# A change to a kernel

A Trainium2 kernel in raw Bass. Each change is traced through the code before it is run; then its result is given, and at the end why.

## The inputs

From the reference program:

~~~python
kernel_name = 'mk_adj_preln_d4_adj_r2_2770e9'
~~~

The reference program's inputs, by name, type and shape:

~~~text
x: float32 [16, 512, 128]
adj: float32 [512, 512]
L0_gnn_alpha_train: float32 [512]
L0_gnn_w: float32 [128, 128]
L0_gnn_d: float32 [128]
L0_gnn_fc_in_w: float32 [128, 128]
L0_gnn_fc_in_b: float32 [128]
L1_gnn_W1: float32 [128, 128]
L1_gnn_b1: float32 [128]
L1_gnn_W2: float32 [128, 128]
L1_gnn_b2: float32 [128]
L2_gnn_W1: float32 [256, 128]
L2_gnn_b1: float32 [256]
L2_gnn_g1: float32 [256]
L2_gnn_be1: float32 [256]
L2_gnn_W2: float32 [128, 256]
L2_gnn_b2: float32 [128]
L2_gnn_g2: float32 [128]
L2_gnn_be2: float32 [128]
L3_gnn_Wg0: float32 [128, 128]
L3_gnn_bg0: float32 [128]
L3_gnn_Wg1: float32 [128, 128]
L3_gnn_bg1: float32 [128]
L3_gnn_Wih: float32 [4, 512, 128]
L3_gnn_Whh: float32 [4, 512, 128]
L3_gnn_bih: float32 [4, 512]
L3_gnn_bhh: float32 [4, 512]
~~~

## The kernel

This version passes the check below. Parts that the changes do not touch are left out, as marked.

~~~python
from contextlib import ExitStack, contextmanager
import numpy as np
import concourse.bass as bass
from concourse import mybir
F32 = mybir.dt.float32
U32 = mybir.dt.uint32
ALU = mybir.AluOpType
ACT = mybir.ActivationFunctionType
AX = mybir.AxisListType
ds = bass.ds
P = 128
NB = 16
N = 512
KB = N // P
D = 128
EULER = 8
DT = 1.0 / EULER
HID2 = 256
LOCAL = 7
LEVELS = 9
TOP = LOCAL
NEWTON = 8
# ... lines 23 to 28 left out
PANEL = 16
PANELS = N // PANEL
NS = 2 * PANEL
QUAD = 32
QUADS = P // QUAD
ROW = P + NS + 1
HEAT = ((512, 512),) * KB
# ... lines 36 to 38 left out
UNITS = sum(NB // nbt // 2 * p for p, nbt, _ in LSTM_PLAN)
# ... lines 40 to 43 left out
def gates_before(p):
    return sum(NB // nbt // 2 * gates_upto(q) for q, nbt, _ in LSTM_PLAN if q < p)
def parts_before(p):
    return sum(NB // nbt // 2 * 4 * (q - 1) for q, nbt, _ in LSTM_PLAN if q < p)
TILES = 8 + 4 * EULER
def tile_of(t):
    g, r = divmod(t, TILES)
# ... lines 51 to 75 stand in the diff
    return {TOP: (2, 2), TOP + 1: (1, 4)}.get(lv, (KB, 1))
COLS = {}
def _pack(name, n):
    COLS[name] = (sum(c for _, c in COLS.values()), n)
for _name, _n in (("alpha", KB), ("d", 1), ("fcb", 1), ("b1", 1), ("l2b1", 2), ("l2g1", 2), ("l2be1", 2),
                  ("l2b2", 1), ("l2g2", 1), ("l2be2", 1), ("bih", SKIPS * 4), ("bhh", SKIPS * 4)):
    _pack(_name, _n)
NCOLS = sum(c for _, c in COLS.values())
class Chain:
    def __init__(self, eng, sem):
        self.eng, self.sem, self.n = eng, sem, 0
    def go(self, ins):
        ins.then_inc(self.sem, 1)
        self.n += 1
# ... lines 90 to 110 left out
def build(nc, t, out):
    with ExitStack() as ctx:
# ... lines 113 to 116 left out
        X = sb("X", [P, NB, KB, D])
        H = sb("H", [P, NB, KB, D])
        C = sb("C", [P, NB * N])
# ... lines 120 to 122 left out
        A = WK[:, 0:KB, :]
# ... lines 124 to 126 left out
        eye = sb("eye", [P, KB, N + 1])
        LT = sb("LT", [P, KB, N])
# ... lines 129 to 132 left out
        ones = sb("ones", [P, P])
# ... lines 134 to 136 left out
        x0T = sb("x0T", [P, 4, N])
        G = sb("G", [P, EULER, D])
        cols = sb("cols", [P, NCOLS])
        rows = sb("rows", [P, 4, D])
# ... lines 141 to 144 left out
        lnc = sb("lnc", [P, 4, NB * KB])
        xcol = sb("xcol", [P, 4])
        tsc = sb("tsc", [P, 16])
        SO = sb("SO", [P, KB, NS])
# ... lines 149 to 163 left out
        WT = [sb(f"WT{u}", [P, KB, D])[:, :, :] for u in range(2)]
        rsrow = sb("rsrow", [P, N])
        bn = sb("bn", [P, 16])
        ps = ctx.enter_context(nc.psum_tensor("ps", [P, 8, 512], F32))
# ... lines 168 to 170 left out
        DO, RR, TT, LE = (big(Hf, k) for k in range(4))
        VV, DG_, MM, XT_ = (big(C[:, :], k) for k in range(4))
        z2row, zrow = DG_[:, 2, :], DG_[:, 3, :]
        VTs = XT_[:, 2, :]
        SIT, SOT = VV[0:NS, 0, :], VV[0:NS, 1, :]
        AS = C[:, KB * N:KB * N + KB * QUADS * ROW].rearrange("p (b q c) -> p b q c", b=KB, q=QUADS)
        SI = AS[:, :, :, P:ROW]
# ... lines 178 to 184 left out
        drow, erow_s = DO[:, 2, :], DO[:, 3, :]
# ... lines 186 to 191 left out
        B0 = A.rearrange("p k (b d) -> p (k b d)", d=D).rearrange("p (b k d) -> p b k d", b=4, k=KB)
        B1 = XT_.rearrange("p k (b d) -> p (k b d)", d=D).rearrange("p (b k d) -> p b k d", b=4, k=KB)
        ST = x0T[:, :, :].rearrange("p q n -> p (q n)")[:, 0:9 * (D + 1)].rearrange("p (k e) -> p k e", k=9)
        DTI = x0T[:, 3, N - D:N]
        w_of = WT
        def r_row(k):
            return (urow, qrow)[k // 4][0:1, (k % 4) * D:(k % 4 + 1) * D]
        def state(k):
            return B1 if k % 2 == 0 else B0
        wcol = {k: cols[:, o:o + n] for k, (o, n) in COLS.items()}
        W = {n: wts[:, k, :] for k, n in enumerate(
            ("fcT", "wT", "W1", "W2", "l2W1a", "l2W1b", "l2W2a", "l2W2b", "Wg0", "Wg1", "fc", "M2"))}
        ident = same[:, 0, :]
# ... lines 205 to 226 left out
        S = {n: sem(n) for n in names}
# ... lines 228 to 244 left out
        table = lnst[:, :, :].rearrange("p a b -> p (a b)")
# ... lines 246 to 266 left out
        def flat(tile):
# ... lines 268 to 272 left out
        def big_of(f, lv, n=1):
# ... lines 274 to 277 left out
        def row_grid(f, lv):
# ... lines 279 to 281 left out
            return f[:, 0:N].rearrange("p (a t) -> p a t", a=a).unsqueeze(2).broadcast_to([P, a, r, width(lv)])
        def col_grid(c, lv):
            a, r = shape(lv)
            return c.rearrange("p (a r) -> p a r", a=a).unsqueeze(3).broadcast_to([P, a, r, width(lv)])
        def seats(lv):
            return min(width(lv), P)
        def to_rows(dst, c, lv, eng):
            n, wr = c.shape[1], seats(lv)
            return eng(dst[:, 0:n * wr].rearrange("p (c t) -> p c t", t=wr), mods(lv).unsqueeze(1).broadcast_to([P, n, wr]),
                       c.unsqueeze(2).broadcast_to([P, n, wr]), ALU.mult)
        def members(lv):
            return ones[:] if width(lv) >= P else same[:, lv + 1, :]
# ... lines 294 to 296 left out
        def _(sp):
            for dst, src in ((A, t["adj"]), (adjT[:], t["adjT"]), (eye[:], t["eye"]), (below, t["below"]),
                             (cols[:], t["cols"]), (wts[:, 0:11, :], t["wts"]), (rows[:], t["rows"]),
                             (same[:], t["same"]), (seat[:], t["seat"])):
                sp.dma_start(dst, src).then_inc(S["loaded"], 16)
            for q in range(3):
                a, b = (0, 6, 11, 16)[q], (0, 6, 11, 16)[q + 1]
                sp.dma_start(X[:, a:b], t["x"][:, a:b]).then_inc(S["loaded"], 16)
            sp.wait_ge(S["ln_in"], 2)
            sp.dma_start(table[:, 0:NEED], t["dc"]).then_inc(S["dc_loaded"], 16)
# ... lines 307 to 309 left out
            for b in range(0, NB, 4):
                sp.wait_ge(S["out_ready"], b + 4)
                sp.dma_start(out[:, b:b + 4], X[:, b:b + 4]).then_inc(S["stored"], 16)
            sp.wait_ge(S["stored"], 16 * 4)
        @block.tensor
        def _(pe):
            mm = nc.tensor.matmul
            def turn(dst, src):
                return nc.tensor.transpose(dst, src, ident)
            pe.wait_ge(S["loaded"], 16 * LOADS)
            pe.wait_ge(S["ones_ready"], 1)
            for k in range(KB):
                m = mm(ps[:, 0, :], ones[:], adjT[:, k, :], start=(k == 0), stop=(k == KB - 1))
            m.then_inc(S["pre_row"], 1)
            for k in range(2):
                pe.wait_ge(S["pre_diag"], k + 1)
                mm(ps[:, 1 + k, :], ones[:], (qrow, urow)[k][:], start=True, stop=True).then_inc(S["pre_row2"], 1)
            pe.wait_ge(S["pre_diag"], 3)
# ... lines 328 to 401 stand in the diff
                for b in range(k, KB):
                    for q in range(QUADS):
                        mm(ps[q * QUAD:(q + 1) * QUAD, 0, 0:c + n],
                           SI[:, b, 0, 2 * j:2 * j + 1].broadcast_to([P, QUAD]), AS[:, b, q, k * QUAD:P + n],
                           start=(b == k), stop=(b == KB - 1), skip_group_check=True)
# ... lines 407 to 425 stand in the diff
                for b in range(k, KB):
# ... lines 427 to 433 stand in the diff
                    reflect(r, r % PANEL, r // P)
                if p < PANELS - 1:
                    panel_update(p)
            pe.wait_ge(S["x_ready"], N - 1)
            pe.wait_ge(S["e_ready"], N - 1)
            mm(ps[:, 1, QUAD:QUAD + NS - 1], spread(E, KB - 1, 1), SI[:, KB - 1, 0, 0:NS - 1],
# ... lines 440 to 451 stand in the diff
                src = MMf[:, 2 * N:3 * N] if w < P else VVf
                bl = max(w // P, 1)
                for jb in range(KB):
                    for q in range(bl):
                        n = jb * bl + q if lv <= TOP else q * KB + jb
                        o = n * P + (2 * N if lv <= TOP else 0)
                        m = turn(ps[:, o // N, o % N:o % N + P], src[:, (jb * bl + q) * P:(jb * bl + q + 1) * P])
# ... lines 459 to 476 left out
            def merge(lv):
# ... lines 478 to 484 left out
                    vectors_turned(lv - 1)
                    vectors_update(lv - 1)
                if lv < LEVELS - 1:
                    pe.wait_ge(S["fl_in"], lv + 1)
                    pe.wait_ge(S["mu_ready"], NEWTON * lv + 1)
# ... lines 490 to 498 stand in the diff
            m.then_inc(S["es_ps"], 1)
            for lv in range(LEVELS):
                merge(lv)
            vectors_turned(LEVELS - 1)
            pe.wait_ge(S["vt_sb"], LEVELS)
            pe.wait_ge(S["qn_sb"], LEVELS - 1)
# ... lines 505 to 528 left out
            for q in reversed(range(KB)):
                c = slice(q * P, (q + 1) * P)
                n = KB - 1 - q
                for b in range(KB):
                    m = turn(ps[:, 7, b * P:(b + 1) * P], V[:, b, c])
# ... lines 534 to 553 left out
            with pe.Fori(0, NB // 2) as i:
# ... lines 555 to 560 left out
                for s in range(2):
                    pe.wait_ge(S["agg_sb"], 2 * i + s + 1)
                    mm(ps[:, 4 * s + 1, :], W["W1"], AG[:, s, :], start=True, stop=True).then_inc(S["h1_ps"], 1)
# ... lines 564 to 641 left out
            for p, nbt, nw in LSTM_PLAN:
# ... lines 643 to 647 left out
                for i in range(turns):
                    for k in range(p):
                        n = i * p + (base + k)
                        done = i * gates_upto(p) + (gates_before(p) + gates_upto(k))
                        for s in range(2):
                            if done > 0:
                                pe.wait_ge(gate_sb[s], done)
# ... lines 655 to 665 left out
            with pe.Fori(0, NB // 2) as i:
                for s in range(2):
                    pe.wait_ge(S["st4"], 2 * i + s + 1)
                    for nb in range(KB):
                        m = turn(ps[:, 4 * s, nb * P:(nb + 1) * P], HS[:, s, nb * P:(nb + 1) * P])
# ... lines 671 to 673 left out
        def _(pool):
# ... lines 675 to 683 left out
            g_ = nc.gpsimd
            pool.wait_ge(S["loaded"], 16 * LOADS)
            g_.memset(x0T[:, :, :], 0.0).then_inc(S["table_in"], 1)
            g_.tensor_copy(E[:, :, 1:2], eye[:, :, 1:2]).then_inc(S["e_ready"], 1)
            for b in range(KB):
                step(g_.memset(QT[:, b, :], 0.0))
                m = g_.tensor_copy(QT[:, b, b * P:(b + 1) * P], ident)
                if b < KB - 1:
                    go(m)
                else:
                    m.then_inc(S["qt_zero"], 1)
            for p in range(PANELS):
                for r in panel_rows(p):
                    k, j, c = r // P, r % PANEL, (r + 1) % 2
# ... lines 698 to 703 stand in the diff
                if s2 is None:
                    step(g_.tensor_scalar(dst, a, s1, None, o1))
                else:
                    step(g_.tensor_scalar(dst, a, s1, s2, o1, o2))
            def merge(lv):
# ... lines 709 to 711 left out
                if lv > 0 and w // 2 < P:
# ... lines 713 to 716 left out
                    g_.tensor_tensor(MM[:, 2, :].rearrange("p (b n t) -> p b n t", b=KB, n=n),
                                     VVf[:, 0:KB * h].rearrange("p (b t) -> p b t", b=KB).unsqueeze(2).broadcast_to([P, KB, n, h]),
                                     same[:, lv, :].rearrange("p (n t) -> p n t", n=n).unsqueeze(1).broadcast_to([P, KB, n, h]),
                                     ALU.mult).then_inc(S["vx_ready"], 1)
                if lv < LEVELS - 1:
# ... lines 722 to 725 left out
                    to_rows(MMf, FR8, lv, g_.tensor_tensor).then_inc(S["fl_in"], 1)
# ... lines 727 to 741 left out
                g_.tensor_tensor(cn["sk"], a, cn["kept"], ALU.mult).then_inc(S["sign_out"], 1)
                for it in range(NEWTON):
                    mu, mu2 = MU[it % 2], MU[(it + 1) % 2]
                    pool.wait_ge(S["mu_ready"], NEWTON * lv + it + 1)
                    if it == 0:
                        scaled(K8[:, 0:4], cn["right"], 2e-5, ALU.mult, 1.0 - 1e-5, ALU.add)
                        scaled(K8[:, 4:8], cn["right"], 2e-5, ALU.mult, -1.0 - 1e-5, ALU.add)
                        g_.tensor_tensor(grid(LEf, lv), grid(LEf, lv), col_grid(cn["gap4"], lv), ALU.mult).then_inc(S["le_ready"], 1)
# ... lines 750 to 752 left out
                    product(Q6[:, 4:6, :], DND.rearrange("p (s c) -> p s c", s=2), mu.unsqueeze(1).broadcast_to([P, 2, KB]), ALU.subtract)
                    product(Q6[:, 1, :], Q6[:, 4, :], Q6[:, 5, :], ALU.add)
                    g_.tensor_tensor(Q6[:, 3, :], Q6[:, 4, :], Q6[:, 5, :], ALU.mult).then_inc(S["pq_ready"], 1)
                    g_.tensor_tensor(PM8.rearrange("p (s c) -> p s c", s=2), mu.unsqueeze(1).broadcast_to([P, 2, KB]),
                                     signs.rearrange("p (s c) -> p s c", s=2), ALU.mult).then_inc(S["pm_ready"], 1)
                    pool.wait_ge(S["lo_ready"], NEWTON * lv + it + 1)
# ... lines 759 to 780 stand in the diff
            pool.wait_ge(S["ut_sb"], 1)
            stage(S["st1"], S["agg_ps"])
            pool.wait_ge(S["ln_out"], 2 * NB)
            stage(S["st2"], S["c_agg_ps"])
            pool.wait_ge(S["ln_out"], 3 * NB)
# ... lines 786 to 794 left out
        def _(act):
            fn = nc.scalar.activation
            def ln_root(k):
                act.wait_ge(S["ln_in"], 2 * k + 1)
                fn(lnc[:, 1, :], lnc[:, 0, :], ACT.Sqrt).then_inc(S["ln_root"], 1)
            def ln(k):
                ln_root(k)
                act.wait_ge(S["ln_in"], 2 * k + 2)
                for b in range(NB):
                    for nb in range(KB):
                        c = b * KB + nb
                        m = fn(H[:, b, nb, :], X[:, b, nb, :], ACT.Relu, bias=lnc[:, 3, c:c + 1],
                               scale=lnc[:, 2, c:c + 1])
# ... lines 808 to 812 left out
            def table_fill():
                act.wait_ge(S["table_in"], 1)
                fn(ST[:, 0, 0:D], W["fc"], ACT.Copy)
                fn(DTI, ident, ACT.Copy, scale=DT)
                fn(ST[:, 0, D:D + 1], wcol["fcb"], ACT.Copy).then_inc(S["table_sb"], 1)
            def table_evict(t):
                act.wait_ge(S["table_ps"], t + 1)
                for a in range((t + 1) // 3 + 1):
                    k0, k1 = 3 * a, min(3 * a + 3, t + 2)
                    m = fn(ST[:, k0:k1, :].rearrange("p k e -> p (k e)"), ps[:, 4 + a, 0:(k1 - k0) * (D + 1)], ACT.Copy)
                m.then_inc(S["table_sb"], 1)
            def table_out():
                act.wait_ge(S["table_ps"], EULER + 1)
                fn(G[:, :, :].rearrange("p k e -> p (k e)"), ps[:, 4:6, :].rearrange("p a e -> p (a e)"), ACT.Copy)
# ... lines 827 to 852 stand in the diff
                    return
                if k == EULER and j == 0 and g > 0:
                    act.wait_ge(S["x_added"], KB * g)
                fn(state(k)[:, :, j, :], ps[:, 4 + t % 4, :].rearrange("p (b d) -> p b d", b=4), ACT.Copy)\
                    .then_inc(S["eu_sb"], 1)
            def reflect(r, j, k):
                act.wait_ge(S["norm_ready"], r)
                fn(tsc[:, 1:2], tsc[:, 2:3], ACT.Sqrt).then_inc(S["root_ready"], 1)
                act.wait_ge(S["u_ready"], r)
                fn(sz[:, k:KB].unsqueeze(2), SI[:, k:KB, 0, 2 * j + 1:2 * j + 2], ACT.Copy, scale=tsc[:, 8:9])
                fn(SO[:, k:KB, 2 * j + 1:2 * j + 2], SI[:, k:KB, 0, 2 * j:2 * j + 1], ACT.Copy, scale=tsc[:, 8:9])                    .then_inc(S["scaled"], 1)
# ... lines 864 to 869 stand in the diff
                    reflect(r, r % PANEL, r // P)
# ... lines 871 to 883 stand in the diff
                if lv < TOP:
                    fn(MM[:, 3, :], ps[:, 2, :], ACT.Copy).then_inc(S["vt_sb"], 1)
                elif lv == TOP:
                    fn(MM[:, 2:4, :], ps[:, 2:4, :], ACT.Copy).then_inc(S["vt_sb"], 1)
                else:
                    fn(MM[:, :, :], ps[:, 0:4, :], ACT.Copy).then_inc(S["vt_sb"], 1)
            def vectors_update(lv):
                act.wait_ge(S["qn_ps"], lv + 1)
                if lv < TOP:
                    blocks16 = flat(QT[:, :, :]).rearrange("p (b n) -> p b n", n=P)[:, 0:16:5, :]
                    fn(blocks16, ps[:, 3, :].rearrange("p (b n) -> p b n", n=P), ACT.Copy).then_inc(S["qn_sb"], 1)
                else:
                    for a in range(2):
                        m = fn(QT[:, 2 * a:2 * a + 2, a * 2 * P:(a + 1) * 2 * P], ps[:, 2 + a, :].rearrange("p (r n) -> p r n", r=2), ACT.Copy)
                    m.then_inc(S["qn_sb"], 1)
            def merge(lv):
# ... lines 900 to 903 left out
                fn(zrow[:, 0:n], ps[:, 1, 0:n], ACT.Copy)
                fn(z2row[:, 0:n], ps[:, 1, 0:n], ACT.Square).then_inc(S["z2_sb"], 1)
                if lv > 0:
                    vectors_update(lv - 1)
                for it in range(NEWTON):
                    act.wait_ge(S["a_ready"], lv * NEWTON + it + 1)
# ... lines 910 to 917 stand in the diff
            fn(roots[:, :, 4:8], roots[:, :, 0:4], ACT.Sqrt).then_inc(S["tables_ready"], 1)
            for lv in range(LEVELS):
                merge(lv)
            vectors_turned(LEVELS - 1)
            act.wait_ge(S["u_ps"], 1)
            fn(U[:, :, :], ps[:, 0:4, :], ACT.Copy).then_inc(S["z_ready"], 1)
            act.wait_ge(S["x_added"], 4 * KB)
            with act.Fori(0, LOCAL) as l:
                act.wait_ge(S["y_ps"], l + 1)
                fn(XT_[:, 0:2, :], ps[:, 5:7, :], ACT.Copy).then_inc(S["y_sb"], 1)
            for n in range(KB):
                act.wait_ge(S["vtr_ps"], n + 1)
                fn(VTs, ps[:, 7, :], ACT.Copy).then_inc(S["vtr_sb"], 1)
                act.wait_ge(S["wy_ps"], n + 1)
                fn(urow[:], ps[:, 4, :], ACT.Copy).then_inc(S["wy_sb"], 1)
                act.wait_ge(S["w_ps"], n + 1)
                fn(qrow[:], ps[:, 5, :], ACT.Copy).then_inc(S["w_sb"], 1)
            act.wait_ge(S["ut_ps"], 1)
            fn(UT[:, :, :], ps[:, 0:4, :], ACT.Copy).then_inc(S["ut_sb"], 1)
            ln(1)
            with act.Fori(0, NB // 2) as i:
                for s in range(2):
                    act.wait_ge(S["agg_ps"], i * 2 + s + 1)
                    fn(AG[:, s, :], ps[:, 4 * s, :], ACT.Copy).then_inc(S["agg_sb"], 1)
                for s in range(2):
                    act.wait_ge(S["h1_ps"], i * 2 + s + 1)
                    fn(HR[:, s, :], ps[:, 4 * s + 1, :], ACT.Relu, bias=wcol["b1"]).then_inc(S["h1_sb"], 1)
            ln(2)
            with act.Fori(0, NB // 2) as i:
                for s in range(2):
                    act.wait_ge(S["c_agg_ps"], i * 2 + s + 1)
                    fn(Ct[:, ds(i * 2 + s, 1), :].rearrange("p o n -> p (o n)"), ps[:, 4 * s, :], ACT.Copy)\
# ... lines 950 to 953 left out
            with act.Fori(0, NB // 2) as i:
                for s in range(2):
                    act.wait_ge(S["d_y_ps"], i * 2 + s + 1)
                    for h in range(2):
                        fn(RL[:, 2 * s + h, :], ps[:, 4 * s + h, :], ACT.Relu, bias=bn[:, 8 + h:9 + h],
                           scale=bn[:, 6 + h:7 + h]).then_inc(S["d_r_sb"], 1)
# ... lines 960 to 962 left out
            with act.Fori(0, NB // 2) as i:
                for s in range(2):
                    fn(RL[:, s, :], H[:, ds(i * 2 + s, 1), :, :].rearrange("p o k d -> p (o k d)"), ACT.Identity,
                       bias=bn[:, 5:6], scale=bn[:, 4:5]).then_inc(S["e_sb"], 1)
                act.wait_ge(S["e_ps"], i * 2 + 2)
            ln(3)
            with act.Fori(0, NB // 2) as i:
                for s in range(2):
                    act.wait_ge(S["g_agg_ps"], i * 2 + s + 1)
                    fn(RL[:, s, :], ps[:, 4 * s, :], ACT.Copy).then_inc(S["g_agg_sb"], 1)
                for s in range(2):
                    act.wait_ge(S["g_h_ps"], i * 2 + s + 1)
                    fn(HS2[:, s, :], ps[:, 4 * s + 1, :], ACT.Relu).then_inc(S["g_h_sb"], 1)
                for s in range(2):
                    act.wait_ge(S["g_agg2_ps"], i * 2 + s + 1)
                    fn(RL[:, 2 + s, :], ps[:, 4 * s + 2, :], ACT.Copy).then_inc(S["g_agg2_sb"], 1)
# ... lines 979 to 984 left out
            for p, nbt, nw in LSTM_PLAN:
                turns, M = NB // nbt // 2, nbt * nw
                for i in range(turns):
                    for k in range(p):
                        n = i * p + (base + k)
                        done = i * gates_upto(p) + (gates_before(p) + gates_upto(k))
                        for s in range(2):
                            for j, q in enumerate(gate_order(k)):
                                act.wait_ge(gate_ps[s], done + (j + 1))
                                if k == 0 and q == 3:
                                    act.wait_ge(hid_ready[s], n)
                                fn(gates[s][:, q, 0:M], ps[:, 4 * s + q, 0:M], ACT.Tanh if q == 2 else ACT.Sigmoid,
                                   bias=lbias[:, 4 * (p - 1) + q:4 * (p - 1) + q + 1]).then_inc(gate_sb[s], 1)
# ... lines 998 to 1001 left out
        def _(dve):
# ... lines 1003 to 1009 left out
            def ln(k):
# ... lines 1011 to 1016 left out
                ts_(lnc[:, 0, :], lnmv[:, :, 1], EPS, None, ALU.add).then_inc(S["ln_in"], 1)
                dve.wait_ge(S["ln_root"], k + 1)
                inv_root(lnc[:, 2, :], lnc[:, 0, :], lnc[:, 1, :], lnc[:, 3, :])
                stt(lnc[:, 3, :], lnmv[:, :, 0], -1.0, lnc[:, 2, :], ALU.mult, ALU.mult).then_inc(S["ln_in"], 1)
# ... lines 1021 to 1026 left out
            v.memset(ones[:], 1.0).then_inc(S["ones_ready"], 1)
# ... lines 1028 to 1045 left out
            def diagonal(dst, col):
                for b in range(KB):
                    m = ts_(dst[:, b * P:(b + 1) * P], ident, col[:, b:b + 1], None, ALU.mult)
# ... lines 1049 to 1060 left out
            for b in range(KB):
                for q in range(QUADS):
                    go(stt(AS[:, b, q, 0:P].rearrange("p (c t) -> p c t", t=QUAD), blocks_of(eye[:, b, 0:N])[:, q], sm[:, 6, b:b + 1],
                           blocks_of(A[:, b, :])[:, q], ALU.mult, ALU.add))
            step(tt(ahT[:, :, :], adjT[:, :, :], eye[:, :, 0:N], ALU.add))
# ... lines 1066 to 1071 left out
            step(tt(LT[:, :, :], adjT[:, :, :], eye[:, :, 0:N], ALU.subtract))
            dve.wait_ge(S["pre_row2"], 3)
            for b in range(KB):
                go(tt(LT[:, b, :], LT[:, b, :], ps[:, 3, :], ALU.mult))
            step(ts_(xcol[:, 0:1], wcol["d"], 0.0, 1.0, ALU.max, ALU.min))
            ts_(urow[:, 0:D], W["wT"], xcol[:, 0:1], None, ALU.mult).then_inc(S["m2_in"], 1)
            dve.wait_ge(S["m2_ps"], 1)
            step(ts_(W["M2"], ident, 1.0 - DT, None, ALU.mult))
            step(stt(W["M2"], ps[:, 4, 0:D], DT, W["M2"], ALU.mult, ALU.add))
# ... lines 1081 to 1087 left out
            go(v.memset(SI, 0.0))
            go(v.memset(SO[:], 0.0))
            ch.wait()
            go(v.tensor_reduce(pick[:], ident.rearrange("p (q t) -> p t q", t=QUAD), AX.X, ALU.add))
            step(tt(SI[:, :, :, 2], four(a_column(0, 0)), below[:, :, 0:1].broadcast_to([P, KB, QUADS]), ALU.mult))
# ... lines 1093 to 1099 stand in the diff
                nv, nb, n, c = len(vecs), KB - k, 2 * j, (KB - k) * QUAD
                out = TMP[:, 0:nv * nb * n].rearrange("p (v b c) -> p v b c", v=nv, b=nb)
                so = SO[:, k:KB, 0:n].unsqueeze(1).broadcast_to([P, nv, nb, n])
                co = ps[:, vecs[0]:vecs[-1] + 1, c:c + n].unsqueeze(2).broadcast_to([P, nv, nb, n])
                return out, tt(out, so, co, ALU.mult)
            def reduced(out, vecs, k):
                nv, nb = len(vecs), KB - k
                return v.tensor_reduce(WG[:, 0:nv * nb].rearrange("p (v b) -> p v b", v=nv), out, AX.X, ALU.add)
            def reflect(p, r, j, k, prev):
                nb, c, last = KB - k, (KB - k) * QUAD, j == PANEL - 1 and p < PANELS - 1
                x, z, u4, z4, next4 = SI[:, k:KB, 0, 2 * j], SI[:, k:KB, 0, 2 * j + 1], *(SI[:, k:KB, :, 2 * j + n] for n in range(3))
                e, a, mask = column(E, k, r % 2), a_column(k, r), column(below, k, r)
                y, g, xb, yb, szv = yv[:, k:KB], gv[:, k:KB], xm[:, k:KB], ymn[:, k:KB], sz[:, k:KB]
# ... lines 1113 to 1163 left out
                m = stt(next4, four(xb), cc, four(yb), ALU.mult, ALU.add)
                if last:
# ... lines 1166 to 1169 left out
                go(ts_(drow[:, r:r + 1], xy, nu, nu, ALU.mult, ALU.mult))
# ... lines 1171 to 1174 left out
                m = stt(column(SO, k, 2 * j), x, k2, szv, ALU.mult, ALU.add)
                if last:
# ... lines 1177 to 1179 left out
            def a_block(b, k):
                return AS[:, b, :, k * QUAD:P].rearrange("p q (c t) -> p q c t", t=QUAD)
            def panel_update(p):
                k = (p + 1) * PANEL // P
                dve.wait_ge(S["sit_ps"], p + 1)
# ... lines 1185 to 1191 stand in the diff
                    m = tt(a_block(b, k), a_block(b, k), blocks_of(ps[:, b, k * P:N]), ALU.add)
                    if b == KB - 1:
                        m.then_inc(S["x_ready"], 1)
                    else:
                        go(m)
# ... lines 1197 to 1211 left out
            go(ts_(erow_s[:, N - 2:N - 1], ps[:, 1, QUAD + NS - 2:QUAD + NS - 1], -1.0, None, ALU.mult))
            dve.wait_ge(S["dots_ps"], N - 1)
            go(v.tensor_copy(drow[:, N - 1:N], ps[:, 3, 0:1]))
# ... lines 1215 to 1217 left out
            go(tt(TT[:, 0, :].rearrange("p (b n) -> p b n", b=KB), erow_s.rearrange("p (b n) -> p b n", b=KB),
                  ident.unsqueeze(1).broadcast_to([P, KB, P]), ALU.mult))
            step(tt(drow, drow, aerow, ALU.subtract))
            v.tensor_reduce(small("t2"), TT[:, 0, :].rearrange("p (b n) -> p b n", b=KB), AX.X, ALU.add).then_inc(S["es_in"], 1)
            step(tt(drow[:, 1:N], drow[:, 1:N], aerow[:, 0:N - 1], ALU.subtract))
            step(tt(TT[:, 1, :].rearrange("p (b n) -> p b n", b=KB), drow.rearrange("p (b n) -> p b n", b=KB),
                    ident.unsqueeze(1).broadcast_to([P, KB, P]), ALU.mult))
            step(v.tensor_reduce(small("D"), TT[:, 1, :].rearrange("p (b n) -> p b n", b=KB), AX.X, ALU.add))
            dve.wait_ge(S["dc_loaded"], 16)
            to_rows(DGf, small("D"), 0, tt).then_inc(S["rhs_ready"], 1)
            for a in range(2):
                m = P + a * 2 * P
                go(v.tensor_copy(es[:, 4 * TOP + 2 * a:4 * TOP + 2 * a + 2], erow_s[:, m - 1:m].broadcast_to([P, 2])))
            go(v.tensor_copy(es[:, 4 * TOP + 4:4 * TOP + 8], erow_s[:, N // 2 - 1:N // 2].broadcast_to([P, KB])))
# ... lines 1232 to 1236 left out
            es9 = es.rearrange("p (l c) -> p l c", l=LEVELS)
            step(stt(gaps, es, -1.0, es, ALU.mult, ALU.max))
            v.tensor_copy(roots[:, :, 0:4], gaps.rearrange("p (l c) -> p l c", l=LEVELS)).then_inc(S["tables_ready"], 1)
# ... lines 1240 to 1251 left out
            def merge(lv):
# ... lines 1253 to 1259 left out
                def total(name, f):
# ... lines 1261 to 1267 left out
                D_, Ds, gap, o = cn["D"], cn["Ds"], gaps[:, 4 * lv:4 * lv + 4], cn["Ds"]
# ... lines 1269 to 1315 left out
                if lv < TOP - 1:
                    step(tt(grid(TTf, lv), grid(RRf, lv), col_grid(cn["ub"], lv), ALU.is_equal))
                    step(tt(grid(TTf, lv), grid(TTf, lv), zs, ALU.mult))
                    v.tensor_reduce(cn["zn"], big_of(TTf, lv).rearrange("p (c t) -> p c t", t=w), AX.X, ALU.add).then_inc(S["sign_in"], 1)
# ... lines 1320 to 1346 left out
                dve.wait_ge(S["mu_ready"], NEWTON * lv + 1)
# ... lines 1348 to 1352 left out
                for it in range(NEWTON):
# ... lines 1354 to 1390 left out
                    dve.wait_ge(S["sqrt_ready"], lv * (NEWTON + 1) + it + 1)
# ... lines 1392 to 1401 left out
                    if it < NEWTON - 1:
                        m.then_inc(S["mu_ready"], 1)
                        dve.wait_ge(S["mu_ready"], NEWTON * lv + it + 2)
# ... lines 1405 to 1425 left out
                dve.wait_ge(S["sqrt_ready"], (lv + 1) * (NEWTON + 1))
# ... lines 1427 to 1456 left out
            v.tensor_copy(tsc[:, 14:15], ones[:, 0:1]).then_inc(S["tri_done"], 1)
# ... lines 1458 to 1473 left out
            with ch.loop(LOCAL) as l:
# ... lines 1475 to 1477 left out
                mb = m.unsqueeze(1).broadcast_to([P, KB, P])
                tt(blk(MM[:, 0, :]), blk(upper), mb, ALU.mult).then_inc(S["gram_sb"], 1)
                tt(blk(MM[:, 1, :]), blk(lower), mb, ALU.mult).then_inc(S["gram_sb"], 1)
# ... lines 1481 to 1490 left out
            dve.wait_ge(S["x_added"], 4 * KB)
            ln(1)
            with dve.Fori(0, NB // 2) as i:
# ... lines 1494 to 1497 left out
                for s in range(2):
                    dve.wait_ge(S["l1_ps"], i * 2 + s + 1)
                    xb = X[:, ds(i * 2 + s, 1), :, :].rearrange("p o k d -> p (o k d)")
                    tt(xb, xb, ps[:, 4 * s + 3, :], ALU.add).then_inc(S["l1_done"], 1)
# ... lines 1502 to 1540 left out
            with dve.Fori(0, NB // 2) as i:
                for s in range(2):
                    dve.wait_ge(S["e_ps"], i * 2 + s + 1)
                    xb = X[:, ds(i * 2 + s, 1), :, :].rearrange("p o k d -> p (o k d)")
                    tt(xb, xb, ps[:, 4 * s, :], ALU.add).then_inc(S["e_done"], 1)
# ... lines 1546 to 1549 left out
            for p, nbt, nw in LSTM_PLAN:
                turns, M = NB // nbt // 2, nbt * nw
                for i in range(turns):
                    for k in range(p):
                        n = i * p + (base + k)
                        done = i * gates_upto(p) + (gates_before(p) + gates_upto(k))
                        for s in range(2):
                            gi, gf, gg, g_o = (gates[s][:, q, 0:M] for q in range(4))
                            ce, tmp = cell[:, s, 0:M], ig[:, s, 0:M]
                            dve.wait_ge(gate_sb[s], done + 2)
                            if k == 0:
                                tt(ce, gi, gg, ALU.mult).then_inc(cell_ready[s], 1)
                                dve.wait_ge(gate_sb[s], done + 3)
                            else:
                                tt(tmp, gi, gg, ALU.mult).then_inc(S["cell_parts"], 1)
                                dve.wait_ge(gate_sb[s], done + 3)
# ... lines 1566 to 1568 left out
                                dve.wait_ge(gate_sb[s], done + 4)
# ... lines 1570 to 1577 left out
            with dve.Fori(0, NB // 2) as i:
                for s in range(2):
                    dve.wait_ge(S["out_ps"], i * 2 + s + 1)
                    xb = X[:, ds(i * 2 + s, 1), :, :].rearrange("p o k d -> p (o k d)")
                    tt(xb, xb, ps[:, 4 * s, :], ALU.add).then_inc(S["out_ready"], 1)
# ... lines 1583 to 1629 left out
~~~

## The check

Each version is built for the chip and then run in the instruction-level simulator with its race detector on. The run must end, and the outputs must be finite and agree with the reference within bounds. A version can fail by a data race, a semaphore race, a deadlock, NaN or inf, wrong values, a read of memory that it has not written, or a refusal by the build. The simulator fills memory that was never written with NaN and refuses most reads of bytes that still belong to an earlier tile.

## Change 1, to the kernel above

~~~diff
--- before.py
+++ after.py
@@ -51,25 +51,53 @@
     if r < 4:
         return g, None, r
     return g, EULER - (r - 4) // 4, r % 4
-UNITS_E = [("w", u) for u in range(EULER + 1)] + [("t", t) for t in range(4 * TILES)]
-SLOT_US = (3.8, 3.8, 3.9, 4.2, 4.9, 6.7, 10.6, 17.0, 28.0)
-def unit_us(kind, i):
-    return 6.0 if kind == "w" else 4.0 if tile_of(i)[1] is not None else 1.8
-def plan_units():
-    total = sum(unit_us(*u) for u in UNITS_E)
-    span = NEWTON * sum(SLOT_US)
-    slots, done, at, n = [], 0.0, 0.0, 0
-    for lv in range(LEVELS):
-        for _ in range(NEWTON):
-            at += SLOT_US[lv]
-            first = n
-            while n < len(UNITS_E) and (done + unit_us(*UNITS_E[n])) / total <= at / span + 1e-9:
-                done += unit_us(*UNITS_E[n])
-                n += 1
-            slots.append(range(first, n))
-    assert n == len(UNITS_E)
-    return slots
-EULER_SLOTS = plan_units()
+REFLECTIONS = N - 2
+class Gaps:
+    def __init__(self):
+        self.tensor, self.scalar, self.pool = {}, {r: [] for r in range(REFLECTIONS + 2)}, {r: [] for r in range(REFLECTIONS + 2)}
+        self.gap, self.seen = 0, {}
+    def at(self, key, r):
+        while len(self.scalar[r]) > 0:
+            r += 1
+        self.scalar[r].append(key)
+        self.seen[key] = r
+        return r
+    def unit(self, key, parts):
+        for part, needs in enumerate(parts):
+            g = max([self.gap] + [2 * self.seen[n] for n in needs])
+            self.tensor[g] = key + (part,)
+            self.gap = g + 1
+        return self.at(key, g // 2 + 1 if g % 2 == 0 else g // 2 + 2)
+def plan_gaps():
+    p = Gaps()
+    p.at(("fill", 0), 0)
+    last = ("fill", 0)
+    for u in range(EULER):
+        p.unit(("table", u), [[last]] * ((u + 1) // 3 + 1))
+        last = ("table", u)
+    p.unit(("out", 0), [[last]] * 4)
+    last = ("out", 0)
+    for u in range(EULER + 1):
+        p.unit(("w", u), [[last]] * KB)
+        last = ("w", u)
+    first = 1
+    for t in range(4 * TILES):
+        g, k, j = tile_of(t)
+        free = [("tile", t - 4)] if t >= 4 else [last]
+        if k is None:
+            if j == 0:
+                for h in range(8):
+                    first = p.at(("input", 8 * g + h), first) + 1
+            p.unit(("tile", t), [free + [("input", 8 * g + 2 * j + 1)]] * 2)
+        elif k == EULER:
+            p.unit(("tile", t), [free + [("tile", t - 1 - j)]])
+        else:
+            r = p.unit(("tile", t), [free] + [[("tile", t - j - 4 + mb)] for mb in range(KB)] + ([[]] if k == 0 else []))
+            if k == 0:
+                p.pool[r + 1].append(t)
+                first = r + 1
+    return p
+PLAN = plan_gaps()
 def width(lv):
     return 2 << lv
 def shape(lv):
@@ -328,74 +356,95 @@
             mm(ps[:, 3, :], ones[:], qrow[:], start=True, stop=True).then_inc(S["pre_row2"], 1)
             pe.wait_ge(S["m2_in"], 1)
             mm(ps[:, 4, 0:D], W["wT"], urow[:, 0:D], start=True, stop=True).then_inc(S["m2_ps"], 1)
-            def table_step(t):
+            def table_part(t, a):
                 pe.wait_ge(S["table_sb"], t + 1)
-                for a in range((t + 1) // 3 + 1):
-                    k0, k1 = 3 * a, min(3 * a + 3, t + 2)
-                    flat = ST[:, k0:k1, :].rearrange("p k e -> p (k e)")
-                    mm(ps[:, 4 + a, 0:(k1 - k0) * (D + 1)], W["M2"], flat, start=True, stop=False, skip_group_check=True)
-                    lo = 1 if a == 0 else 0
-                    m = mm(ps[:, 4 + a, lo * (D + 1):(k1 - k0) * (D + 1)], ident,
-                           ST[:, k0 + lo - 1:k1 - 1, :].rearrange("p k e -> p (k e)"),
-                           start=False, stop=(a > 0), skip_group_check=True)
-                    if a == 0:
-                        m = mm(ps[:, 4, 0:D], ident, DTI, start=False, stop=True, skip_group_check=True)
-                m.then_inc(S["table_ps"], 1)
-            def table_out():
+                k0, k1 = 3 * a, min(3 * a + 3, t + 2)
+                flat_ = ST[:, k0:k1, :].rearrange("p k e -> p (k e)")
+                mm(ps[:, 4 + a, 0:(k1 - k0) * (D + 1)], W["M2"], flat_, start=True, stop=False, skip_group_check=True)
+                lo = 1 if a == 0 else 0
+                m = mm(ps[:, 4 + a, lo * (D + 1):(k1 - k0) * (D + 1)], ident,
+                       ST[:, k0 + lo - 1:k1 - 1, :].rearrange("p k e -> p (k e)"),
+                       start=False, stop=(a > 0), skip_group_check=True)
+                if a == 0:
+                    m = mm(ps[:, 4, 0:D], ident, DTI, start=False, stop=True, skip_group_check=True)
+                if a == (t + 1) // 3:
+                    m.then_inc(S["table_ps"], 1)
+            def out_part(a):
                 pe.wait_ge(S["table_sb"], EULER + 1)
-                for k in range(EULER):
-                    turn(ps[:, 4 + k // 4, (k % 4) * D:(k % 4 + 1) * D], ST[:, k, 0:D])
-                for k in range(EULER):
-                    m = mm(ps[0:1, 6 + k // 4, (k % 4) * D:(k % 4 + 1) * D], ST[:, k, D:D + 1], ident,
-                           start=True, stop=True)
-                m.then_inc(S["table_ps"], 1)
-            def w_tile(u):
+                if a < 2:
+                    for k in range(4 * a, 4 * a + 4):
+                        turn(ps[:, 4 + k // 4, (k % 4) * D:(k % 4 + 1) * D], ST[:, k, 0:D])
+                else:
+                    for k in range(4 * a - 8, 4 * a - 4):
+                        m = mm(ps[0:1, 6 + k // 4, (k % 4) * D:(k % 4 + 1) * D], ST[:, k, D:D + 1], ident,
+                               start=True, stop=True)
+                    if a == 3:
+                        m.then_inc(S["table_ps"], 1)
+            def w_part(u, nb):
                 k = EULER - u
                 if u == 0:
                     pe.wait_ge(S["table_sb"], EULER + 2)
                 else:
                     pe.wait_ge(S["w_tile_sb"], u)
-                for nb in range(KB):
-                    o = ps[:, 4 + u % 2, nb * D:(nb + 1) * D]
-                    if u > 0:
-                        for mb in range(KB):
-                            mm(o, LT[:, mb, nb * P:(nb + 1) * P], w_of[(u - 1) % 2][:, mb, :], start=(mb == 0), stop=False)
-                    m = mm(o, ones[0:1, :], r_row(k) if u > 0 else rows[0:1, 0, :], start=(u == 0), stop=True)
-                m.then_inc(S["w_tile_ps"], 1)
-            def euler_tile(t):
+                o = ps[:, 4 + u % 2, nb * D:(nb + 1) * D]
+                if u > 0:
+                    for mb in range(KB):
+                        mm(o, LT[:, mb, nb * P:(nb + 1) * P], w_of[(u - 1) % 2][:, mb, :], start=(mb == 0), stop=False)
+                m = mm(o, ones[0:1, :], r_row(k) if u > 0 else rows[0:1, 0, :], start=(u == 0), stop=True)
+                if nb == KB - 1:
+                    m.then_inc(S["w_tile_ps"], 1)
+            def tile_part(t, part):
                 g, k, j = tile_of(t)
                 bank = 4 + t % 4
-                if t >= 4:
-                    pe.wait_ge(S["eu_sb"], t - 3)
-                else:
-                    pe.wait_ge(S["w_tile_sb"], EULER + 1)
+                if part == 0:
+                    if t >= 4:
+                        pe.wait_ge(S["eu_sb"], t - 3)
+                    else:
+                        pe.wait_ge(S["w_tile_sb"], EULER + 1)
                 if k is None:
-                    pe.wait_ge(S["x0_ready"], 4 * g + j + 1)
-                    for nb in range(KB):
+                    pe.wait_ge(S["x0_ready"], 8 * g + 2 * j + 2)
+                    for nb in range(2 * part, 2 * part + 2):
                         m = turn(ps[:, bank, nb * P:(nb + 1) * P], B0[:, j, nb, :])
+                    if part == 1:
+                        m.then_inc(S["eu_ps"], 1)
+                    return
+                last = {EULER: 0, 0: 1 + KB}.get(k, KB)
+                if part == 0:
+                    if k == EULER:
+                        pe.wait_ge(S["eu_sb"], t - j)
+                    for q in range(4):
+                        m = mm(ps[:, bank, q * D:(q + 1) * D], x0T[:, q, j * P:(j + 1) * P],
+                               W["fcT"] if k == EULER else G[:, k, :], start=(q == 0), stop=(part == last and q == 3), skip_group_check=True)
+                elif part <= KB:
+                    mb = part - 1
+                    pe.wait_ge(S["eu_sb"], t - j - 4 + mb + 1)
+                    m = mm(ps[:, bank, :], LT[:, mb, j * P:(j + 1) * P], state(k + 1)[:, :, mb, :],
+                           start=False, stop=(part == last), skip_group_check=True)
+                else:
+                    m = mm(ps[:, bank, :], ident, w_of[EULER % 2][:, j, :].unsqueeze(1).broadcast_to([P, 4, D]),
+                           start=False, stop=True, skip_group_check=True)
+                if part == last:
                     m.then_inc(S["eu_ps"], 1)
+            def pause(r, h):
+                piece = PLAN.tensor.get(2 * (r - 1) + h)
+                if piece is None:
+                    keep_clock(HEAT[r // P][h])
                     return
-                pe.wait_ge(S["eu_sb"], t - j)
-                if k < EULER:
-                    for mb in range(KB):
-                        mm(ps[:, bank, :], LT[:, mb, j * P:(j + 1) * P], state(k + 1)[:, :, mb, :],
-                           start=(mb == 0), stop=False, skip_group_check=True)
-                if k == 0:
-                    mm(ps[:, bank, :], ident, w_of[EULER % 2][:, j, :].unsqueeze(1).broadcast_to([P, 4, D]),
-                       start=False, stop=False, skip_group_check=True)
-                for q in range(4):
-                    m = mm(ps[:, bank, q * D:(q + 1) * D], x0T[:, q, j * P:(j + 1) * P],
-                           W["fcT"] if k == EULER else G[:, k, :], start=(k == EULER and q == 0), stop=(q == 3), skip_group_check=True)
-                m.then_inc(S["eu_ps"], 1)
+                kind, i, part = piece
+                if kind == "table":
+                    table_part(i, part)
+                elif kind == "out":
+                    out_part(part)
+                elif kind == "w":
+                    w_part(i, part)
+                else:
+                    tile_part(i, part)
             pe.wait_ge(S["lt_ready"], 1)
-            for u in range(EULER):
-                table_step(u)
-            table_out()
             def spread(tile, b, c):
                 return tile[:, b, c:c + 1].broadcast_to([P, P])
             def keep_clock(n):
                 if n:
-                    mm(ps[:, 7, 0:n], ident, eye[:, 0, 0:n], start=True, stop=True)
+                    mm(ps[:, 2, 0:n], ident, eye[:, 0, 0:n], start=True, stop=True)
             def reflect(r, j, k):
                 n, c = 2 * j + 1, (KB - k) * QUAD
                 pe.wait_ge(S["x_ready"], r)
@@ -407,19 +456,19 @@
                 pe.wait_ge(S["e_ready"], r)
                 mm(ps[:, 1, c:c + n], spread(E, k, j % 2), SI[:, k, 0, 0:n],
                    start=True, stop=True).then_inc(S["coef_ps"], 1)
-                keep_clock(HEAT[k][0])
+                pause(r, 0)
                 pe.wait_ge(S["dots_in"], r)
                 mm(ps[:, 3, 0:3], ones[:], dots[:], start=True, stop=True).then_inc(S["dots_ps"], 1)
-                keep_clock(HEAT[k][1])
+                pause(r, 1)
             def panel_update(p):
                 k = (p + 1) * PANEL // P
                 pe.wait_ge(S["u_ready"], (p + 1) * PANEL - 1)
                 for b in range(k, KB):
-                    m = turn(ps[0:NS, 5, b * P:(b + 1) * P], SI[:, b, 0, 0:NS])
+                    m = turn(ps[0:NS, 2, b * P:(b + 1) * P], SI[:, b, 0, 0:NS])
                 m.then_inc(S["sit_ps"], 1)
                 pe.wait_ge(S["so_ready"], p + 1)
                 for b in range(k, KB):
-                    m = turn(ps[0:NS, 6, b * P:(b + 1) * P], SO[:, b, 0:NS])
+                    m = turn(ps[0:NS, 3, b * P:(b + 1) * P], SO[:, b, 0:NS])
                 m.then_inc(S["sot_ps"], 1)
                 pe.wait_ge(S["sit_sb"], p + 1)
                 pe.wait_ge(S["sot_sb"], p + 1)
@@ -427,7 +476,7 @@
                     mm(ps[:, b, k * P:N], SOT[:, b * P:(b + 1) * P], SIT[:, k * P:N], start=True, stop=True)\
                         .then_inc(S["panel_ps"], 1)
             pe.wait_ge(S["tri_zeroed"], 1)
-            mm(ps[:, 5, 0:1], ident[:, 0:1].broadcast_to([P, P]), AS[:, 0, 0, 0:1], start=True, stop=True)\
+            mm(ps[:, 3, 0:1], ident[:, 0:1].broadcast_to([P, P]), AS[:, 0, 0, 0:1], start=True, stop=True)\
                 .then_inc(S["d0_ps"], 1)
             for p in range(PANELS):
                 for r in panel_rows(p):
@@ -440,12 +489,6 @@
                start=True, stop=True).then_inc(S["coef_ps"], 1)
             pe.wait_ge(S["dots_in"], N - 1)
             mm(ps[:, 3, 0:1], ones[:], dots[:, 0:1], start=True, stop=True).then_inc(S["dots_ps"], 1)
-            def euler_unit(u):
-                kind, i = UNITS_E[u]
-                if kind == "w":
-                    w_tile(i)
-                else:
-                    euler_tile(i)
             def vectors_turned(lv):
                 w = width(lv)
                 pe.wait_ge(S["vx_ready"] if w < P else S["v_ready"], min(lv, LOCAL - 2) + 1 if w < P else lv + 1)
@@ -490,9 +533,6 @@
                     for c in range(2):
                         m = mm(ps[:, c, 0:n], members(lv), MMf[:, c * n:(c + 1) * n], start=True, stop=True)
                     m.then_inc(S["fl_ps"], 1)
-                for it in range(NEWTON):
-                    for u in EULER_SLOTS[lv * NEWTON + it]:
-                        euler_unit(u)
             pe.wait_ge(S["es_in"], 1)
             for l in range(LOCAL):
                 m = mm(ps[:, 3, 4 * l:4 * l + 4], seat[:, l, :], small("t2"), start=True, stop=True)
@@ -698,6 +738,11 @@
                     pool.wait_ge(S["x_ready"], r)
                     g_.tensor_tensor(xm[:, k:KB].unsqueeze(2), SI[:, k:KB, 0, 2 * j:2 * j + 1], below[:, k:KB, r:r + 1], ALU.mult)                        .then_inc(S["xm_ready"], 1)
                     g_.tensor_copy(E[:, k:KB, c:c + 1], eye[:, k:KB, r + 1:r + 2]).then_inc(S["e_ready"], 1)
+                    for t_ in PLAN.pool[r]:
+                        g, _, i = tile_of(t_)
+                        pool.wait_ge(S["eu_sb"], t_ + 1)
+                        xb = X[:, 4 * g:4 * g + 4, i, :]
+                        g_.tensor_tensor(xb, xb, B1[:, :, i, :], ALU.add).then_inc(S["x_added"], 1)
             def product(dst, a, b, o=ALU.mult):
                 step(g_.tensor_tensor(dst, a, b, o))
             def scaled(dst, a, s1, o1, s2=None, o2=None):
@@ -759,22 +804,10 @@
                     product(M8, L8, K8)
                     product(mu2, L8[:, 0:4], L8[:, 4:8], ALU.subtract)
                     g_.tensor_scalar(mu2, mu2, 0.5, None, ALU.mult).then_inc(S["br_ready"], 1)
-                    for u in EULER_SLOTS[lv * NEWTON + it]:
-                        x_add(u)
                 if lv < LEVELS - 1:
                     pool.wait_ge(S["fl_ps"], lv + 1)
                 n = seats(lv)
                 to_rows(MMf, cn["gone"], lv, g_.tensor_tensor).then_inc(S["idg_ready"], 1)
-            def x_add(u):
-                kind, t = UNITS_E[u]
-                if kind == "w":
-                    return
-                g, k, j = tile_of(t)
-                if k != 0:
-                    return
-                pool.wait_ge(S["eu_sb"], t + 1)
-                xb = X[:, 4 * g:4 * g + 4, j, :]
-                g_.tensor_tensor(xb, xb, B1[:, :, j, :], ALU.add).then_inc(S["x_added"], 1)
             for lv in range(LEVELS):
                 merge(lv)
             pool.wait_ge(S["ln_out"], NB)
@@ -827,26 +860,21 @@
                 fn(urow[0:1, :], ps[0:1, 6, :], ACT.Copy)
                 fn(qrow[0:1, :], ps[0:1, 7, :], ACT.Copy).then_inc(S["table_sb"], 1)
             table_fill()
-            for u in range(EULER):
-                table_evict(u)
-            table_out()
             ln_root(0)
             def w_evict(u):
                 act.wait_ge(S["w_tile_ps"], u + 1)
                 fn(w_of[u % 2], ps[:, 4 + u % 2, :].rearrange("p (k d) -> p k d", k=KB), ACT.Copy).then_inc(S["w_tile_sb"], 1)
-            def euler_input(g):
-                if g == 0:
+            def euler_input(i):
+                g, q, h = i // 8, i // 2 % 4, i % 2
+                if i == 0:
                     act.wait_ge(S["ln_in"], 2)
-                for q in range(4):
-                    for nb in range(KB):
-                        c = (4 * g + q) * KB + nb
-                        m = fn(B0[:, q, nb, :], X[:, 4 * g + q, nb, :], ACT.Relu, bias=lnc[:, 3, c:c + 1],
-                               scale=lnc[:, 2, c:c + 1])
-                    m.then_inc(S["x0_ready"], 1)
+                for nb in range(2 * h, 2 * h + 2):
+                    c = (4 * g + q) * KB + nb
+                    m = fn(B0[:, q, nb, :], X[:, 4 * g + q, nb, :], ACT.Relu, bias=lnc[:, 3, c:c + 1],
+                           scale=lnc[:, 2, c:c + 1])
+                m.then_inc(S["x0_ready"], 1)
             def euler_evict(t):
                 g, k, j = tile_of(t)
-                if k is None and j == 0:
-                    euler_input(g)
                 act.wait_ge(S["eu_ps"], t + 1)
                 if k is None:
                     fn(x0T[:, j, :], ps[:, 4 + t % 4, :], ACT.Copy).then_inc(S["eu_sb"], 1)
@@ -864,6 +892,17 @@
                 fn(erow_s[:, r - 1:r], tsc[:, 7:8], ACT.Copy, scale=-1.0)
                 fn(srow_u[:, r - 1:r], tsc[:, 8:9], ACT.Copy, scale=-1.0)
                 fn(V[:, k:KB, r - 1:r], SI[:, k:KB, 0, 2 * j:2 * j + 1], ACT.Copy).then_inc(S["saved"], 1)
+                for kind, i in PLAN.scalar[r]:
+                    if kind == "table":
+                        table_evict(i)
+                    elif kind == "out":
+                        table_out()
+                    elif kind == "w":
+                        w_evict(i)
+                    elif kind == "input":
+                        euler_input(i)
+                    else:
+                        euler_evict(i)
             act.wait_ge(S["tri_zeroed"], 1)
             for p in range(PANELS):
                 for r in panel_rows(p):
@@ -871,13 +910,7 @@
                 if p < PANELS - 1:
                     k = (p + 1) * PANEL // P
                     act.wait_ge(S["sit_ps"], p + 1)
-                    fn(SIT[:, k * P:N], ps[0:NS, 5, k * P:N], ACT.Copy).then_inc(S["sit_sb"], 1)
-            def euler_unit(u):
-                kind, i = UNITS_E[u]
-                if kind == "w":
-                    w_evict(i)
-                else:
-                    euler_evict(i)
+                    fn(SIT[:, k * P:N], ps[0:NS, 2, k * P:N], ACT.Copy).then_inc(S["sit_sb"], 1)
             def vectors_turned(lv):
                 n = (1, 2, 4)[max(lv - TOP + 1, 0)]
                 act.wait_ge(S["vt_ps"], lv + 1)
@@ -910,8 +943,6 @@
                     fn(small("absa"), QF[:, 1, :], ACT.Abs).then_inc(S["abs_ready"], 1)
                     act.wait_ge(S["disc_ready"], lv * (NEWTON + 1) + it + 1)
                     fn(small("root"), small("disc"), ACT.Sqrt).then_inc(S["sqrt_ready"], 1)
-                    for u in EULER_SLOTS[lv * NEWTON + it]:
-                        euler_unit(u)
                 act.wait_ge(S["disc_ready"], lv * (NEWTON + 1) + NEWTON + 1)
                 fn(small("root"), small("disc"), ACT.Sqrt).then_inc(S["sqrt_ready"], 1)
             act.wait_ge(S["tables_ready"], 1)
@@ -1093,7 +1124,7 @@
             v.tensor_copy(tsc[:, 0:1], ones[:, 0:1]).then_inc(S["tri_zeroed"], 1)
             v.tensor_copy(tsc[:, 3:4], ones[:, 0:1]).then_inc(S["x_ready"], 1)
             dve.wait_ge(S["d0_ps"], 1)
-            go(v.tensor_copy(drow[:, 0:1], ps[:, 5, 0:1]))
+            go(v.tensor_copy(drow[:, 0:1], ps[:, 3, 0:1]))
             def column(tile, k, c):
                 return tile[:, k:KB, c:c + 1].rearrange("p b o -> p (b o)")
             def corrections(j, vecs, k):
@@ -1185,7 +1216,7 @@
                 dve.wait_ge(S["saved"], (p + 1) * PANEL - 1)
                 go(v.tensor_copy(SI[:, k:KB, :, 0], SI[:, k:KB, :, NS]))
                 dve.wait_ge(S["sot_ps"], p + 1)
-                v.tensor_copy(SOT[:, k * P:N], ps[0:NS, 6, k * P:N]).then_inc(S["sot_sb"], 1)
+                v.tensor_copy(SOT[:, k * P:N], ps[0:NS, 3, k * P:N]).then_inc(S["sot_sb"], 1)
                 done = sum(KB - (q + 1) * PANEL // P for q in range(p))
                 for b in range(k, KB):
                     dve.wait_ge(S["panel_ps"], done + b - k + 1)
~~~

### Trace

1. Hunks in order.
 - Planner: `UNITS_E`/`EULER_SLOTS` are replaced by `PLAN`, with PE gaps `2*(r-1)+h`, one ACT slot per r, and Pool slots.
 - PE: table, out, w and tile units are cut into parts. Banks 4-7; semaphores `table_*`, `w_tile_*`, `eu_*`, `x0_ready` (now 8 per group). Tile matmul order changes.
 - `keep_clock` moves from bank 7 to bank 2. `pause` replaces its two calls.
 - Panel transposes move from banks 5, 6 to 2, 3. `d0` moves from bank 5 to 3. ACT and DVE readers follow.
 - Merge loops on PE, Pool and ACT lose their Euler units. Pool's `x_added` moves into the reflection loop.
 - ACT: `ln_root(0)` follows `table_fill` directly, inputs are cut in halves, and slots run after `saved`.

2. Planner, tables. `fill` takes slot 0. Table 0 is gap 0, slot 1; table 1 is gap 2, slot 2; table 2 is gaps 4, 5, slot 4. Then 8-9 slot 6, 12-13 slot 8, 16-18 slot 10, 20-22 slot 12, 24-26 slot 14. `out` is 28-31, slot 17. w0 is 34-37, slot 20, and each w adds 6 gaps, so w8 is 82-85, slot 44. The first eight inputs take free slots 3, 5, 7, 9, 11, 13, 15, 16.

3. Planner, tiles. Tiles 0-3 take gaps 88-95, slots 46-49. Tiles 4-7 take 98-101, slots 50, 51, 52, 53. Tile 8 takes 102, 103, 104, 105, 106 (its last part needs slot 53), slot 54. Each later k below EULER takes 20 gaps, and k=0 takes 24, so group 0 ends near gap 267. Eight inputs then cost about 16 gaps before the next group, roughly 194 per group, ending near gap 850 and r near 425. Does anything fall off the end? There are 1020 gaps, so no part or Pool slot is lost, provided `panel_rows`, left out, yields r=1..510; the `x_ready` N-1 wait agrees with that.

4. Could ACT evict units out of order? Base slots rise with the gap, and `at` takes the first free slot, so a later unit lands after an earlier one. Input order also rises through `first`. The counts `eu_ps >= t + 1` and `table_ps >= t + 1` therefore meet in issue order.

5. Deadlock? An even gap in reflection r is evicted in ACT slot r or later, an odd one in r+1 or later. PE passes both before ACT needs them. A consumer is placed at `2 * self.seen[n]`, which is `pause(seen+1, 0)`. ACT slot r follows `norm_ready` and `u_ready` of r and does not need PE work of r+1 past that pause. At a panel edge, PE waits for `sit_sb`, which ACT issues after the slot of the panel's last r; that slot needs only gaps already issued. Pool slot r+1 waits for `eu_sb` of slot r after issuing its own `xm_ready` and `e_ready`. No cycle shows.

6. `ln_root(0)` waits for `ln_in` 1. In the old program ACT reached it only after the tables and before reflections, so DVE's `ln(0)` had to precede the reflections. Input 0 in slot 3 waits `ln_in` 2, which DVE issues right after `ln_root`. It closes.

7. Table counts. Fill gives `table_sb` 1, evict t gives t+2, and `table_part(t, a)` waits t+1. Part counts `(u+1)//3+1` match `a == (t + 1) // 3`, so `table_ps` rises once per step. `out_part` uses k 0-3 and 4-7 in banks 4, 5, then k 0-3 in bank 6 and 4-7 in bank 7, with one increment at a=3. ACT waits 9, then `table_sb` is 10, which w0 requires.

8. w parts. The wait `w_tile_sb >= u` precedes each part, so bank 4+u%2 was evicted two units earlier, and `w_of[(u-1)%2]` is written. Evict u overwrites `w_of[u % 2]`, last read by unit u-1, already done on in-order PE.

9. Tile accumulation. Part 0 issues four D-column matmuls with `start=(q == 0)`. Does this lose columns? The Trainium skill's PSUM page says a first matmul clears the bits of its whole bank in the quadrants written, so q=1..3 find clear bits and overwrite; the four full-bank LT products then add. `last` is 0, 4 or 5, and parts are 1, 5 or 6: equal. Other matmuls in between use banks 0-3, so they do not clear those bits.

10. Tile hazards. Bank 4+t%4 is reused after `eu_sb >= t-3`. Tile part mb waits `t-j-4+mb+1`, exactly the evict of chunk mb of state k+1. Evict of state k chunk j overwrites state k+2, read by tiles of k+1, which PE finished before `eu_ps` t+1. `x0T` for EULER tiles waits `t - j`, all four evicts; a later group's `x0T` is overwritten only after its own `eu_ps`, after all older reads. ST and DTI are dead by then.

11. Inputs. Group g+1 writes B0 from slot r+1 on, after ACT evicted the last k=0 tile, which read B0. PE waits `8g+2j+2`, the second half of row j. It closes.

12. `x_added`. Pool waits `t_+1` and adds B1 into X rows whose relu input was already taken. ACT waits `x_added >= KB*g` before B1 is rewritten for the next group, at least eight slots later. The total is 16, as `4 * KB` demands.

13. Bank 2. Printed reflect uses banks 0, 1, 3, so `keep_clock` meets only the panel work. SIT is turned into bank 2, ACT copies it, and the panel product for b=2 waits `sit_sb`. DVE reads bank 2 in its panel add; the next `keep_clock` comes after PE's `x_ready` wait, raised by the add for b=3, later on strict-FIFO DVE. No collision.

14. Bank 3. SOT follows `so_ready`, raised after the printed `drow` step of that reflection. Its copy precedes `sot_sb`, which gates the b=3 product. The next dots follow `x_ready`. `d0` is copied on DVE before any later `dots_in`, if DVE raises that; its line is left out. The pre-stage LT read of bank 3 precedes `lt_ready`.

15. SBUF lifetimes are the largest move: B0, B1, x0T and WT are now written during reflections. B0 is A, whose last printed reads build AS before `tri_zeroed`, which ACT awaits. B1 is XT_, the fourth big block, C columns 6144-8191 if `big` cuts equal blocks. AS covers 2048 to 2048+4*4*161=4624, and SIT/SOT lie in VV, 0-2047. No overlap. WT is its own allocation. Where `below` and `TMP` live is left out; `below` is read in every reflection, so an alias with XT_ or A would break it, but no printed line shows one.

16. urow and qrow row 0 already had to survive reflections in the old order, so the late `table_out` does not meet a printed writer. Merges lose matched producers and consumers together on all three engines.

17. No printed line gives a fault. The riskiest access is ACT's write of B1 and B0 during reflections, closed for AS by the 4624 bound and for A by `act.wait_ge(S["tri_zeroed"], 1)`; the unprinted home of `below` leaves a residue, which would appear as a race. The forecast is a pass.

Verdict before the run: it passes the check (chance of passing: 72 in 100).

### Result

The version passed the check. It also gave the right result on a Trainium2 chip.

## Why change 1 passed

A near version deadlocked:

~~~text
DeadlockException: Deadlock detected!
simulate(): machine quiescent with 66 timeline(s) still parked — deadlock:
  core 0 I-11958: parked on SemWait { wait: SyncWait { sync_type: semaphore, id: 130, ant_name: Some("x_ready"), wait_mode: sem_ge_imm, wait_value: Some(53), wait_reg: None }, receive_overhead_ns: 35 }
  core 0 I-15373: parked on SemWait { wait: SyncWait { sync_type: semaphore, id: 134, ant_name: Some("norm_ready"), wait_mode: sem_ge_imm, wait_value: Some(53), wait_reg: None }, receive_overhead_ns: 8 }
[cut]
~~~

From that version to this one:

~~~diff
--- before.py
+++ after.py
@@ -411,5 +411,6 @@
                 last = {EULER: 0, 0: 1 + KB}.get(k, KB)
                 if part == 0:
-                    pe.wait_ge(S["eu_sb"], t - j)
+                    if k == EULER:
+                        pe.wait_ge(S["eu_sb"], t - j)
                     for q in range(4):
                         m = mm(ps[:, bank, q * D:(q + 1) * D], x0T[:, q, j * P:(j + 1) * P],
~~~

The riskiest place is PE's wait inside a gap: `pause` runs inside `reflect`, so a wait there for a later ACT slot blocks the loop. That rule follows from the code.

For a tile with k below EULER, `plan_gaps` gives part 0 only the need `free`, that is tile t-4. For tile 8 this is tile 4, slot 50, and the part sits in gap 102 = `pause(52, 0)`. The printed waits match: part 0 takes `eu_sb` 5, and the LT parts wait `t - j - 4 + mb + 1`, which is 5 to 8, in gaps 103 to 106. Tile 7 is evicted in slot 53, and its reader sits in `pause(54, 0)`.

The near version also had `pe.wait_ge(S["eu_sb"], t - j)` on every non-input part 0. At tile 8 that is 8: PE stops in reflection 52 until ACT's slot 53. ACT reaches that slot only after `norm_ready` 53, the wait in the message. PE has not yet issued the `dots_ps` of reflection 52, so DVE likely cannot finish it; the parked `x_ready` 53 is likely Pool's. Now `if k == EULER:` restricts the wait. Dropping it is safe for `x0T`: PE passed the EULER tiles' wait for 4 evictions earlier in its own program.

The trace in hindsight. Step 5 decided it, with step 10's match of `t-j-4+mb+1` to the evict of chunk mb. Neither compared part 0's waits with its need `free`, the spot where the near version stopped.

Step 3's estimates are close: "ends near gap 267" is 265; "roughly 194 per group" is 194 (first k=7 tile at 102, then 296); "near gap 850" is 847; "r near 425" is ACT slot 425. The conclusion, inside 1020 gaps, stands.

Steps 3, 6, 14 and 15 rested partly on left-out lines: `panel_rows`, DVE's `ln(0)`, the raise of `so_ready`, the home of `below`. The simulator pass settles the `below` doubt for the simulator; the chip run gave the right result.

To carry over. When units are planned into another loop's gaps, compare every wait in each part with the needs the planner used for that part: a wait stronger than its planned need can block the loop that must satisfy it.
